# A change to a kernel

A Trainium2 kernel in raw Bass. Each change is traced through the code before it is run; then its result is given, and at the end why.

## The inputs

From the reference program:

~~~python
kernel_name = 'mk_conv_attn_hybrid_d4_conv_nchw128_r2_2c6f0f'
~~~

The reference program's inputs, by name, type and shape:

~~~text
x: float32 [8, 64, 32, 32]
L0_conv_w_theta: float32 [32, 64]
L0_conv_w_phi: float32 [32, 64]
L0_conv_w_g: float32 [32, 64]
L0_conv_w_last: float32 [64, 32]
L1_conv_w_d: float32 [64, 64, 9]
L1_conv_b_d: float32 [64]
L1_conv_w_u: float32 [64, 64, 9]
L1_conv_b_u: float32 [64]
L1_conv_w_r: float32 [64, 64, 9]
L1_conv_b_r: float32 [64]
L1_conv_w_l: float32 [64, 64, 9]
L1_conv_b_l: float32 [64]
L2_attn_Wq: float32 [512, 64]
L2_attn_Wk: float32 [512, 64]
L2_attn_Wv: float32 [512, 64]
L2_attn_Wu: float32 [64, 512]
L2_attn_bu: float32 [64]
L2_ffn_sigma: float32 [16]
L2_ffn_phi: float32 [2048, 16]
L2_ffn_M_u: float32 [4, 3, 64, 64]
L2_ffn_M_phi_plus: float32 [4, 16, 64, 64]
L2_ffn_M_phi_minus: float32 [4, 16, 64, 64]
L2_ffn_log_weights: float32 [4]
L2_ffn_gumbel: float32 [4]
L3_attn_Wq: float32 [64, 64]
L3_attn_bq: float32 [64]
L3_attn_Wk: float32 [64, 64]
L3_attn_bk: float32 [64]
L3_attn_Wv: float32 [64, 64]
L3_attn_bv: float32 [64]
L3_attn_Wo: float32 [64, 64]
L3_attn_bo: float32 [64]
L3_ffn_gate_w: float32 [32, 64]
L3_ffn_gate_b: float32 [32]
L3_ffn_weight1: float32 [32, 65, 256]
L3_ffn_weight2: float32 [32, 257, 64]
~~~

## The kernel

This version passes the check below. Parts that the changes do not touch are left out, as marked.

~~~python
import numpy as np
from contextlib import ExitStack
import concourse.bass as bass
from concourse import mybir
from concourse.alu_op_type import AluOpType as ALU
F32 = mybir.dt.float32
BF16 = mybir.dt.bfloat16
F16 = mybir.dt.float16
ACT = mybir.ActivationFunctionType
AX = mybir.AxisListType
ds = bass.ds
B, C, H, W = 8, 64, 32, 32
T = H * W
P = 2 * C
G = B // 2
HALF = (slice(0, C), slice(C, P))
BANK = 512
TAPS = 9
PAIRS = W // 2
# ... lines 20 to 24 left out
def open_pools(nc, ctx):
    def sb(name, shape, dt=F32):
        return ctx.enter_context(nc.sbuf_tensor(name, shape, dt))
    def pb(name, shape, dt=F32):
        return ctx.enter_context(nc.psum_tensor(name, shape, dt))
    def sem(name):
        return nc.alloc_semaphore(name=name)
    return sb, pb, sem
def setup_stage(nc, m, ins):
    with ExitStack() as ctx:
        sb, pb, sem = open_pools(nc, ctx)
        x_in, w_in, ident_ok, zeroed, const_ok = sem("x_in"), sem("w_in"), sem("ident_ok"), sem("pads_zeroed"), sem("const_ok")
        with nc.Block() as block:
            def load_x(eng, p):
                eng.dma_start(m.x[HALF[p], :, :], ins["x"][p::2].rearrange("g c h w -> c g (h w)")).then_inc(x_in, 16)
            @block.sync
            def _(sp):
                load_x(sp, 0)
                sp.dma_start(m.w_g[:, :], ins["L0_conv_w_g"]).then_inc(w_in, 16)
                sp.dma_start(m.w_last[:, :], ins["L0_conv_w_last"]).then_inc(w_in, 16)
                sp.wait_ge(x_in, 32)
            @block.scalar
            def _(act):
                load_x(act, 1)
                act.dma_start(m.w_theta[:, :], ins["L0_conv_w_theta"]).then_inc(w_in, 16)
                act.dma_start(m.w_phi[:, :], ins["L0_conv_w_phi"]).then_inc(w_in, 16)
                act.wait_ge(w_in, 64)
            @block.gpsimd
            def _(pool):
                nc.gpsimd.memset(m.ident[:, :], 0.0).then_inc(zeroed, 1)
                nc.gpsimd.memset(m.average[:, :], 0.0).then_inc(zeroed, 1)
                pool.wait_ge(zeroed, 2)
                nc.gpsimd.affine_select(out=m.ident[:, :], in_=m.ident[:, :], compare_op=ALU.not_equal, fill=1.0,
                                        base=0, pattern=[[-1, P]], channel_multiplier=1).then_inc(ident_ok, 1)
                nc.gpsimd.memset(m.rows[:, :, :, :], 0.0).then_inc(zeroed, 1)
                for t in (m.lin_q[:, :], m.lin_kv[:, :, :], m.lin_o[:, :]):
                    nc.gpsimd.memset(t, 0.0).then_inc(zeroed, 1)
                pool.wait_ge(zeroed, 6)
# ... lines 63 to 73 left out
def nonlocal_stage(nc, m, extra):
# ... lines 75 to 78 left out
    with ExitStack() as ctx:
        sb, pb, sem = open_pools(nc, ctx)
# ... lines 81 to 89 left out
        probs = [sb(f"probs{i}", [P, T]) for i in range(2)]
# ... lines 91 to 93 left out
        nmax, rsum, rinv = sb("nmax", [P, 4]), sb("rsum", [P, 4]), sb("rinv", [P, 4])
# ... lines 95 to 98 left out
        wl_t, wl_c, fused, fused_c, placed = sem("wl_t"), sem("wl_c"), sem("fused"), sem("fused_c"), sem("x_placed")
        q_ok, z_ok, q_c, z_c, xg_ok, qg_ok, vg_ok = (sem("nl_" + n) for n in ("queries", "values", "queries_taken", "values_taken", "xg", "qg", "vg"))
        s_score, s_max, s_exp, s_tr, s_ta, s_td, s_pv, s_inv, s_wide, s_scale, s_mul, s_add = (sem("nl_" + n) for n in (
# ... lines 102 to 106 left out
        with nc.Block() as block:
# ... lines 108 to 120 left out
            def _(pe):
                pe.sem_inc(s_tr, 4)
                pe.sem_inc(s_pv, 2)
                nc.tensor.transpose(turned[0:C // 2, 0, 0:C], m.w_last[:, :], m.ident[0:C, 0:C]).then_inc(wl_t, 1)
# ... lines 125 to 190 left out
            def _(act):
# ... lines 192 to 195 left out
                nc.scalar.copy(xg[:, :], m.x[:, 0, :]).then_inc(xg_ok, 1)
# ... lines 197 to 201 left out
                def exp(g, i):
                    act.wait_ge(s_max, g * NB + (i + 1))
                    act.wait_ge(s_tr, 2 * (g * NB) + (2 * i + 2))
                    nc.scalar.activation(probs[i % 2][:, :], scores[i % 2][:, :], ACT.Exp, bias=nmax[:, i % 4:i % 4 + 1],
                                         accum_out=rsum[:, i % 4:i % 4 + 1]).then_inc(s_exp, 1)
# ... lines 207 to 210 left out
                def body(g, more):
                    for i in range(NB):
                        take(g, i)
                        if i == 0:
                            act.wait_ge(s_pv, g * NR + 2)
                            nc.scalar.copy(vg[:, :, :], values[:, ds(g * KT, KT), :]).then_inc(vg_ok, 1)
                        for ahead in (i + 1, i + 2) if i % 2 else ():
                            if ahead == NB - 1 and more:
                                act.wait_ge(s_score, g * NB + NB)
                                nc.scalar.copy(xg[:, :], m.x_flat[:, ds(g * T + T, T)]).then_inc(xg_ok, 1)
# ... lines 221 to 228 left out
            def _(dve):
# ... lines 230 to 263 left out
                def add(g, n):
# ... lines 265 to 267 left out
                    nc.vector.tensor_tensor(dst, scaled[:, :].rearrange("p (h a q) -> p h a q", h=8, a=1), dst, ALU.add).then_inc(s_add, 1)
# ... lines 269 to 291 left out
def conv_passes(nc, m, grid, first, tag, extra=None):
    LINES = H
    FWD, BWD = LINES - 1, LINES - 2
    with ExitStack() as ctx:
        sb, pb, sem = open_pools(nc, ctx)
        conv = [pb(f"conv{tag}{k}", [P, BANK])[:, 0:B * PAIRS].rearrange("p (b q) -> p b q", q=PAIRS) for k in range(2)]
        running = [sb(f"running{tag}{k}", [P, B, ROWP]) for k in range(2)]
        added = [sb(f"added{tag}{k}", [P, B, PAIRS]) for k in range(2)]
        fetch_ok, line_ok, conv_ok, saved, padded = (sem(n + tag) for n in ("line_fetched", "line_ready", "conv_ready", "line_saved", "running_padded"))
# ... lines 301 to 310 left out
        with nc.Block() as block:
            @block.tensor
            def _(pe):
                def step(n, odd, wn):
# ... lines 315 to 325 left out
            def _(dve):
                for k in range(2):
                    nc.vector.memset(running[k][:, :, :], 0.0).then_inc(padded, 1)
                dve.wait_ge(padded, 2)
                nc.vector.tensor_copy(running[0][:, :, :], grid[:, 0, :, :]).then_inc(line_ok, 1)
                def step(n, odd, wn):
# ... lines 332 to 334 left out
                    nc.vector.scalar_tensor_tensor(out=running[odd][:, :, PADP:PADP + PAIRS], in0=conv[odd][:, :, :], scalar=m.conv_bias[:, wn:wn + 1],
                                                   in1=added[odd][:, :, :], op0=ALU.add, op1=ALU.max).then_inc(line_ok, 1)
                steps(dve, step)
            @block.scalar
            def _(act):
                act.sem_inc(saved, 1)
                def fetch(line, odd):
                    nc.scalar.copy(added[odd][:, :, :], at(line)).then_inc(fetch_ok, 1)
                def step(n, odd, line, ahead=None):
                    act.wait_ge(line_ok, n + 1)
                    nc.scalar.copy(at(line), running[odd][:, :, PADP:PADP + PAIRS]).then_inc(saved, 1)
# ... lines 346 to 397 left out
def layernorm_stage(nc, m, out_piece, tag, extra=None):
# ... lines 399 to 401 left out
    with ExitStack() as ctx:
        sb, pb, sem = open_pools(nc, ctx)
# ... lines 404 to 408 left out
        cen_ok, sq_ok, var_ok, dev_ok, inv_ok, scaled_ok, back_ok, out_ok = (sem(n + tag) for n in (
            "centred_ready", "square_ready", "var_ready", "dev_ready", "inv_ready", "scaled_ready", "turned_back", "normed_ready"))
        with nc.Block() as block:
# ... lines 412 to 432 left out
            def _(act):
                for u in range(N + AHEAD):
# ... lines 435 to 439 left out
                    if 1 <= u <= N:
                        act.wait_ge(var_ok, u)
                        nc.scalar.activation(dev[:, u - 1, :], var[:, u - 1, :], ACT.Sqrt, bias=m.eps[:, 0:1], scale=1.0 / C).then_inc(dev_ok, 1)
                    if u >= AHEAD:
                        act.wait_ge(back_ok, u - AHEAD + 1)
                        nc.scalar.copy(out_piece(u - AHEAD), back[(u - AHEAD) % 2][:, :].rearrange("p (c n) -> p c n", n=P)).then_inc(out_ok, 1)
            @block.vector
            def _(dve):
                for u in range(N + 1):
                    if u < N:
                        dve.wait_ge(sq_ok, u + 1)
                        nc.vector.tensor_reduce(var[:, u, :], square[u % 2][:, :, :], axis=AX.X, op=ALU.add).then_inc(var_ok, 1)
# ... lines 452 to 464 left out
NW = CHUNK // WINDOW
# ... lines 466 to 485 left out
def window_attention_stage(nc, m):
    HG = HEADS // 4
    NT = HG * NW * 2
    with ExitStack() as ctx:
        sb, pb, sem = open_pools(nc, ctx)
# ... lines 491 to 493 left out
        probs = sb("win_probs", [P, HG, NW, P])
        probs_t = sb("win_probs_t", [P, HG, NW, P])
        heads_t = sb("win_heads_t", [P, HG, NW, P])
        rmax, rsum, rinv = (sb(n, [P, NT]) for n in ("win_max", "win_sum", "win_inv"))
# ... lines 498 to 502 left out
        (win_ok, q_ok, q_act, q_dve, s_ok, xt_ok, xt_c, sub_ok, p_ok, pt_ok, pt_act, pt_dve, z_ok, max_ok, sum_ok, inv_ok, n_ok,
         zt_c, o_ok, o_c) = (sem("w_" + n) for n in (
# ... lines 505 to 516 left out
        with nc.Block() as block:
# ... lines 518 to 532 left out
            def _(pe):
# ... lines 534 to 575 left out
                def output(i):
# ... lines 577 to 580 left out
                    mm.then_inc(o_ok, 1)
                def attend(i, odd):
# ... lines 583 to 585 left out
                    if not (isinstance(i, int) and i == 0):
                        pe.wait_ge(o_c, i)
# ... lines 588 to 609 left out
            def _(act):
# ... lines 611 to 620 left out
                def exps(i):
# ... lines 622 to 624 left out
                    nc.scalar.activation(probs[:, :, :, :], shifted[:, :, :, :], ACT.Exp).then_inc(p_ok, 1)
# ... lines 626 to 628 left out
                def take_heads(i):
                    act.wait_ge(z_ok, i + 1)
                    if not (isinstance(i, int) and i == 0):
                        act.wait_ge(o_ok, i)
# ... lines 633 to 647 left out
            def _(dve):
# ... lines 649 to 653 left out
                def shift(i):
# ... lines 655 to 657 left out
                    if not (isinstance(i, int) and i == 0):
                        dve.wait_ge(p_ok, i)
# ... lines 660 to 664 left out
                def normalise(i):
                    dve.wait_ge(p_ok, i + 1)
                    nc.vector.tensor_reduce(rsum[:, :], probs[:, :, :, :].rearrange("p g w (a n) -> p (g w a) n", a=2), axis=AX.X, op=ALU.add).then_inc(sum_ok, 1)
# ... lines 668 to 670 left out
                    whole = probs[:, :, :, :].rearrange("p g w (a n) -> p (g w a) n", a=2)
# ... lines 672 to 675 left out
                def add(i):
                    dve.wait_ge(o_ok, i + 1)
                    x = m.x_flat[:, ds(i * CHUNK, CHUNK)]
                    nc.vector.scalar_tensor_tensor(out=x, in0=o_ps, scalar=m.win_bias[:, 0:1], in1=x, op0=ALU.add, op1=ALU.add).then_inc(o_c, 1)
                def body(i, odd):
                    if loops(i, 1):
                        shift(i + 1)
                    if loops(i, -1):
                        add(i - 1)
# ... lines 685 to 694 left out
                add(LAST)
FILTERS = 16
SCALES = 4
AR = 3
# ... lines 699 to 708 left out
def spectral_stage(nc, m):
    KP = FILTERS // 2
    with ExitStack() as ctx:
        sb, pb, sem = open_pools(nc, ctx)
        u = sb("sp_u", [P, T])
        apart = sb("sp_apart", [P, 2, AR - 1 + T])
# ... lines 715 to 719 left out
        (u_ok, apart_ok, ut_hi, ut_ok, ut_c, f_ok, f_act, f_dve, mk_ok, mix_ok, ar_ok, o_c, zero, first_ok) = (sem("st_" + n) for n in (
            "u", "apart", "ut_high", "ut", "ut_taken", "filtered", "taken_act", "taken_dve", "mix_in", "mixed", "ar_done", "added", "zeroed", "first"))
        def out_of(lo, cnt, par):
            half, first = lo // (T // 2), lo % (T // 2) // 2
            return o_ps[HALF[par], half, :, first:first + cnt // 2]
        def tokens(piece, i):
            return ut[:, piece, :, 2 * i:2 * i + 2, :, :].rearrange("p b i a c -> p b (i a) c")
        def turned(i):
            return f_ps[i][:, 0:BANK].rearrange("p (i b c) -> p b i c", b=2, c=C)
# ... lines 729 to 736 stand in the diff
            @block.tensor
            def _(pe):
                pe.sem_inc(mix_ok, 2)
                pe.sem_inc(ar_ok, 1)
                pe.wait_ge(first_ok, 1)
                pe.wait_ge(m.table_in, 16 * PIECES16 * FILTERS)
                with pe.Fori(0, G) as g:
                    pe.wait_ge(u_ok, g + 1)
                    pe.wait_ge(f_act, g * (2 * FILTERS) + 2)
                    pe.wait_ge(f_dve, g * (2 * FILTERS) + 2)
                    for i in range(SPANS):
                        for par in range(2):
                            first = SPAN * (SPANS - 1 - i) + 1 - par
                            mm = nc.tensor.transpose(f_ps[i // 2][:, (i % 2) * SPAN + par * P:(i % 2) * SPAN + (par + 1) * P],
                                                     u[:, first:first + SPAN - 1:2], m.ident[:, :])
                        mm.then_inc(ut_ok, 1)
                    pe.wait_ge(apart_ok, g * 2 + 2)
                    pe.wait_ge(o_c, g + 1)
                    opened = set()
                    for tap in range(AR):
                        if tap == AR - 1:
                            pe.wait_ge(ut_c, g * 2 + 2)
                        for seg, (lo, cnt) in enumerate(SEGMENTS):
                            for par in range(2):
                                first = AR - 1 - tap + lo + par
                                bank = (lo // (T // 2), par)
                                mm = nc.tensor.matmul(out_of(lo, cnt, par), m.ar[:, SCALES - 1 - seg, tap * C:(tap + 1) * C],
                                                      apart[:, :, first:first + cnt - 1:2], start=bank not in opened, stop=False, skip_group_check=True)
                                opened.add(bank)
# ... lines 766 to 794 left out
            def _(act):
                act.sem_inc(f_act, 2)
                act.wait_ge(zero, 1)
                with act.Fori(0, G) as g:
                    act.wait_ge(ar_ok, g + 1)
                    source = m.normed[:, ds(g * (T // 128), T // 128), :].rearrange("p n t -> p (n t)")
                    for b in range(2):
                        nc.scalar.copy(apart[HALF[b], b, AR - 1:], source[HALF[b], :]).then_inc(apart_ok, 1)
                    act.wait_ge(ut_ok, g * 4 + 4)
                    for i in range(2):
                        nc.scalar.copy(tokens(0, i), turned(i)).then_inc(ut_hi, 1)
                    with act.Fori(0, KP) as j:
                        for n in range(2):
                            for b in range(2):
                                act.wait_ge(f_ok, g * (2 * FILTERS) + j * 4 + (2 * n + b + 1))
                                if b == 0:
                                    act.wait_ge(mix_ok, g * FILTERS + j * 2 + (n + 1))
# ... lines 812 to 817 stand in the diff
                dve.sem_inc(f_dve, 2)
                dve.sem_inc(o_c, 1)
                with dve.Fori(0, G) as g:
                    for i in range(2):
                        dve.wait_ge(ut_hi, g * 2 + (i + 1))
                        nc.vector.tensor_tensor(tokens(1, i), turned(i), tokens(0, i), ALU.subtract).then_inc(ut_c, 1)
                    with dve.Fori(0, KP) as j:
                        for n in range(2):
                            for b in range(2):
# ... lines 827 to 833 left out
                    for b in range(2):
                        for par in range(2):
                            x = m.x[HALF[b], ds(g, 1), par::2].rearrange("c g (h n) -> c (g h) n", h=2)
                            last = nc.vector.tensor_tensor(x, o_ps[HALF[par], :, b, :], x, ALU.add)
                    last.then_inc(o_c, 1)
# ... lines 839 to 844 left out
def linear_attention_stage(nc, m):
# ... lines 846 to 849 left out
    with ExitStack() as ctx:
        sb, pb, sem = open_pools(nc, ctx)
# ... lines 852 to 861 left out
        (kv_ok, kv_c, ke_ok, mn_ok, phi_ok, s_ok, s_c, ksum, q_ok, qe_ok, pq_ok, v_ok, d_ok, h_ok, t_ok, t_c, o_ok, o_c, ones_ok) = (
            sem("l_" + n) for n in ("kv", "kv_taken", "key_exp", "key_min", "phi_k", "sums", "sums_masked", "key_sums", "q", "q_exp", "phi_q", "heads",
# ... lines 864 to 866 left out
        with nc.Block() as block:
            @block.tensor
            def _(pe):
# ... lines 870 to 875 left out
                def sum_up(u):
                    g = u // 2
                    pe.wait_ge(phi_ok, u + 1)
                    if g >= 2:
                        pe.wait_ge(s_c, g - 1)
# ... lines 881 to 898 left out
                for g in range(G):
                    pe.wait_ge(pq_ok, g + 1)
                    pe.wait_ge(s_c, G)
                    for half in HALVES:
                        if g and half == 0:
                            pe.wait_ge(o_c, 2 * g)
# ... lines 905 to 910 left out
                    for n, half in enumerate(HALVES):
                        pe.wait_ge(h_ok, 2 * g + n + 1)
# ... lines 913 to 917 left out
                    for n, c in enumerate(HALVES):
                        pe.wait_ge(t_c, 2 * g + n + 1)
                        out = big[0][:, 2 * c:2 * c + 2, :].rearrange("p a c -> p (a c)")
                        nc.tensor.matmul(out, m.lin_o[:, :], heads_t[:, c * BANK:(c + 1) * BANK], start=True, stop=True).then_inc(o_ok, 1)
# ... lines 922 to 929 left out
            def _(act):
                for u in range(UNITS):
# ... lines 932 to 934 left out
                    nc.scalar.activation(key_e[u % 2][:, :, :], kv[u % 2][:, :, 0:P], ACT.Exp).then_inc(ke_ok, 1)
                def exp_queries(g):
# ... lines 937 to 939 left out
                    nc.scalar.activation(q_e[g % 2][:, :], q_ps[:, :], ACT.Exp, bias=m.lin_bias[:, 0:1]).then_inc(qe_ok, 1)
                def relu_queries(g):
                    nc.scalar.activation(q_r[g % 2][:, :], q_ps[:, :], ACT.Relu, bias=m.lin_bias[:, 0:1]).then_inc(qe_ok, 1)
                exp_queries(0)
                relu_queries(0)
                for g in range(G):
                    if g + 1 < G:
                        exp_queries(g + 1)
                    for n, half in enumerate(HALVES):
                        act.wait_ge(t_ok, 2 * g + n + 1)
                        if g:
                            act.wait_ge(o_ok, 2 * g - 1 + n)
                        nc.scalar.copy(heads_t[:, half * BANK:(half + 1) * BANK], s_ps[half][:, :]).then_inc(t_c, 1)
# ... lines 953 to 955 left out
            def _(dve):
                def take_keys(u):
# ... lines 958 to 960 left out
                    nc.vector.tensor_tensor(kv[u % 2][:, :, 0:2 * P], big[u % 2][:, :, :],
                                            m.lin_rows[:, :, :].rearrange("p a (b c) -> p b (a c)", b=1).to_broadcast([P, HT4, 2 * P]), ALU.add).then_inc(kv_c, 1)
                def phi_keys(u):
                    dve.wait_ge(mn_ok, u + 1)
                    nc.vector.scalar_tensor_tensor(out=kv[u % 2][:, :, 0:P], in0=kv[u % 2][:, :, 0:P], scalar=0.0, in1=key_e[u % 2][:, :, :],
                                                   op0=ALU.max, op1=ALU.add).then_inc(phi_ok, 1)
                def mask(g):
                    dve.wait_ge(s_ok, 2 * g + 2)
                    nc.vector.tensor_tensor(sums[:, g, 0:P], s_ps[g % 2][:, 0:P], m.lin_mask[:, :], ALU.mult).then_inc(ksum, 1)
                    nc.vector.tensor_scalar(sums[:, g, P:P + NH], m.lin_mask[:, ::HEAD_DIM], s_ps[g % 2][:, P:P + 1], None, ALU.mult).then_inc(s_c, 1)
                def phi_queries(g):
                    dve.wait_ge(qe_ok, 2 * g + 2)
                    nc.vector.scalar_tensor_tensor(out=q_e[g % 2][:, :], in0=q_e[g % 2][:, :], scalar=1.0, in1=q_r[g % 2][:, :],
                                                   op0=ALU.min, op1=ALU.add).then_inc(pq_ok, 1)
# ... lines 975 to 983 left out
                for g in range(G):
                    for n, half in enumerate(HALVES):
                        part = inv[:, half * HT4:(half + 1) * HT4, :]
                        dve.wait_ge(v_ok, 2 * g + n + 1)
                        nc.vector.tensor_scalar(part, big[half][:, :, P:P + NH], m.eps[:, 0:1], None, ALU.add).then_inc(d_ok, 1)
# ... lines 989 to 993 left out
                        nc.vector.tensor_tensor(heads[:, half * HT4:(half + 1) * HT4, :].rearrange("p t (h d) -> p t h d", d=HEAD_DIM),
                                                big[half][:, :, 0:P].rearrange("p t (h d) -> p t h d", d=HEAD_DIM),
                                                part.to_broadcast([P, HT4, NH, HEAD_DIM]), ALU.mult).then_inc(h_ok, 1)
                    if g + 1 < G:
                        phi_queries(g + 1)
                    for n, c in enumerate(HALVES):
                        dve.wait_ge(o_ok, 2 * g + n + 1)
                        x = m.x_flat[:, g * T + c * BANK:g * T + (c + 1) * BANK]
                        nc.vector.scalar_tensor_tensor(out=x, in0=big[0][:, 2 * c:2 * c + 2, :].rearrange("p a c -> p (a c)"), scalar=m.lin_bias[:, 1:2], in1=x,
                                                       op0=ALU.add, op1=ALU.add).then_inc(o_c, 1)
EXPERTS = 32
HIDDEN = 256
HT = HIDDEN // P
TOP = 8
STRIP = 32
STRIPS = P // STRIP
GROUPS = EXPERTS // STRIPS
QUADS = B // 4
# ... lines 1012 to 1021 stand in the diff
        kept_t = [sb(f"ex_kept_t{q}", [P, TILES, P]) for q in range(QUADS)]
        xt = sb("ex_xt", [P, G, TILES, P])
        top = [sb(f"ex_top{q}", [P, TOP]) for q in range(QUADS)]
        stat = sb("ex_stat", [P, QUADS, 4])
        pooled = sb("ex_pooled", [C + 1, EXPERTS, STRIP])
        hidden = sb("ex_hidden", [P, GROUPS, HIDDEN])
        hidden_t = sb("ex_hidden_t", [P, GROUPS, HT, STRIPS, B])
        made = sb("ex_made", [C, B, EXPERTS])
        spread = sb("ex_spread", [P, G, P])
        l_ps = [pb(f"ex_l{q}", [P, T]) for q in range(QUADS)]
        t_ps = [pb(f"ex_t{q}", [P, BANK]) for q in range(2)]
# ... lines 1033 to 1048 stand in the diff
                        sp.dma_start(out[2 * g + p].rearrange("c h w -> c (h w)"), m.x[HALF[p], g, :]).then_inc(done, 16)
                sp.wait_ge(done, 16 * B)
            @block.gpsimd
            def _(pool):
                nc.gpsimd.memset(gate_t[:, :], 0.0).then_inc(zeroed, 1)
                nc.gpsimd.memset(spread[:, :, :], 0.0).then_inc(zeroed, 1)
                nc.gpsimd.memset(pooled[:, :, :], 0.0).then_inc(zeroed, 1)
                pool.wait_ge(zeroed, 3)
# ... lines 1057 to 1065 stand in the diff
                    if n == 1:
                        pe.wait_ge(g_c, 2)
                        for gg in range(G):
                            for c in range(2):
                                mm = nc.tensor.matmul(l_ps[gg // 2][(gg % 2) * C:(gg % 2 + 1) * C, c * BANK:(c + 1) * BANK], gate_t[:, :],
                                                      m.normed[:, gg * 8 + c * 4:gg * 8 + c * 4 + 4, :].rearrange("p n t -> p (n t)"), start=True, stop=True)
                            mm.then_inc(l_ok, 1)
                    if n >= 2:
                        pe.wait_ge(x_c, n - 1)
                    for t in range(4):
                        mm = nc.tensor.transpose(t_ps[n % 2][:, t * P:(t + 1) * P], m.normed[:, g * 8 + half * 4 + t, :], m.ident[:, :])
                    mm.then_inc(x_t, 1)
                pe.wait_ge(x_c, 2 * G)
                for q in range(QUADS):
                    pe.wait_ge(keep_ok, q + 1)
                    for half in range(2):
                        if q:
                            pe.wait_ge(k_c, half + 1)
                        for t in range(4):
                            tile = half * 4 + t
                            mm = nc.tensor.transpose(t_ps[half][:, t * P:(t + 1) * P], kept[q][:, tile * P:(tile + 1) * P], m.ident[:, :])
                        mm.then_inc(k_t, 1)
                for g in range(G):
                    if g % 2 == 0:
                        pe.wait_ge(k_c, g + 2)
                    for t in range(TILES):
                        mm = nc.tensor.matmul(b_ps[:, g * P:(g + 1) * P], xt[:, g, t, :], kept_t[g // 2][:, t, :], start=(t == 0), stop=(t == TILES - 1))
                    mm.then_inc(p_ok, 1)
                pe.wait_ge(p_c, B)
                pe.wait_ge(m.ex_in, 16 * 3)
                for q in range(GROUPS):
                    for e in range(STRIPS):
                        mm = nc.tensor.matmul(h_ps[q // 4][e * STRIP:(e + 1) * STRIP, q % 4, :], pooled[:, q * STRIPS + e, :], m.ex_w1[:, q * STRIPS + e, :],
                                              start=True, stop=True, skip_group_check=True)
                    if q % 4 == 3:
                        mm.then_inc(h_ok, 1)
                for n in range(GROUPS // 2):
                    pe.wait_ge(h_c, n // 2 + 1)
                    if n >= 2:
                        pe.wait_ge(ht_c, n - 1)
                    for k in range(4):
                        mm = nc.tensor.transpose(t_ps[n % 2][:, k * P:(k + 1) * P], hidden[:, 2 * n + k // 2, (k % 2) * P:(k % 2 + 1) * P], m.ident[:, :])
                    mm.then_inc(ht_ok, 1)
                pe.wait_ge(ht_c, GROUPS // 2)
                for e in range(0, EXPERTS, 2):
                    for t in range(HT):
                        for p in range(2):
                            mm = nc.tensor.matmul(b_ps[HALF[p], e // 2 * B:(e // 2 + 1) * B], m.ex_w2[:, e + p, t, :],
                                                  hidden_t[:, (e + p) // STRIPS, t, (e + p) % STRIPS, :], start=(t == 0), stop=(t == HT - 1), skip_group_check=True)
                mm.then_inc(m_ok, 1)
                pe.wait_ge(m_c, 2)
                for q in range(QUADS):
                    mm = nc.tensor.transpose(a_ps[:, q * C:(q + 1) * C], made[:, 4 * q:4 * q + 4, :].rearrange("c b e -> c (b e)"), m.ident[0:C, 0:C])
                mm.then_inc(s_t, 1)
                pe.wait_ge(s_c, B)
                for g in range(G):
                    for c in range(2):
                        n = 2 * g + c
                        if n >= 2:
                            pe.wait_ge(o_c, n - 1)
# ... lines 1126 to 1138 stand in the diff
                        nc.scalar.copy(kept_t[q][:, half * 4:half * 4 + 4, :], t_ps[half][:, :].rearrange("p (t c) -> p t c", c=P)).then_inc(k_c, 1)
                for n in range(2):
                    act.wait_ge(h_ok, n + 1)
                    nc.scalar.activation(hidden[:, 4 * n:4 * n + 4, :], h_ps[n], ACT.Gelu).then_inc(h_c, 1)
            @block.vector
            def _(dve):
                dve.wait_ge(g_t, 1)
                dve.wait_ge(zeroed, 4)
# ... lines 1147 to 1156 stand in the diff
                for q in range(QUADS):
                    def link(ins_):
                        nonlocal n
                        n += 1
                        ins_.then_inc(step, 1)
                        dve.wait_ge(step, n)
                    dve.wait_ge(e_ok, q + 1)
                    link(nc.vector.reciprocal(stat[:, q, 2:3], stat[:, q, 1:2]))
                    link(nc.vector.tensor_scalar(probs[q][:, :], probs[q][:, :], stat[:, q, 2:3], None, ALU.mult))
                    link(nc.vector.max(top[q][:, :], probs[q][:, :]))
                    link(nc.vector.match_replace(kept[q][:, :], top[q][:, :], probs[q][:, :], 0.0))
                    nc.vector.tensor_tensor(kept[q][:, :], probs[q][:, :], kept[q][:, :], ALU.subtract).then_inc(keep_ok, 1)
                dve.wait_ge(p_ok, G)
                for g in range(G):
                    for p in range(2):
                        b = 2 * g + p
                        src = b_ps[HALF[p], g * P + (b % 4) * EXPERTS:g * P + (b % 4 + 1) * EXPERTS]
                        nc.vector.tensor_copy(pooled[0:C, :, b], src).then_inc(p_c, 1)
                for n in range(GROUPS // 2):
                    dve.wait_ge(ht_ok, n + 1)
                    nc.vector.tensor_copy(hidden_t[:, 2 * n:2 * n + 2, :, :, :].rearrange("p q t e b -> p (q t) e b"),
                                          t_ps[n % 2][:, :].rearrange("p (k e b) -> p k e b", k=4, e=STRIPS)[:, :, :, 0:B]).then_inc(ht_c, 1)
                dve.wait_ge(m_ok, 1)
                for p in range(2):
                    nc.vector.tensor_tensor(made[:, :, p::2].rearrange("c b e -> c e b"), b_ps[HALF[p], 0:B * EXPERTS // 2].rearrange("c (e b) -> c e b", b=B),
                                            b2_t[:, p::2].to_broadcast([C, EXPERTS // 2, B]), ALU.add).then_inc(m_c, 1)
                dve.wait_ge(s_t, 1)
                for b in range(B):
                    rows = slice((b % 4) * EXPERTS, (b % 4 + 1) * EXPERTS)
                    nc.vector.tensor_copy(spread[rows, b // 2, (b % 2) * C:(b % 2 + 1) * C], a_ps[rows, (b // 4) * C:(b // 4 + 1) * C]).then_inc(s_c, 1)
                for n in range(2 * G):
                    dve.wait_ge(o_ok, n + 1)
                    x = m.x_flat[:, n * BANK:(n + 1) * BANK]
                    nc.vector.tensor_tensor(x, t_ps[n % 2][:, :], x, ALU.add).then_inc(o_c, 1)
def expert_load(nc, m, ins, eng):
    eng.dma_start(m.ex_w1[:, :, :], ins["L3_ffn_weight1"].rearrange("e d h -> d e h")).then_inc(m.ex_in, 16)
# ... lines 1193 to 1205 stand in the diff
    raw.sigma = sb("sigma", [FILTERS, 2])
    raw.logits, raw.gumbel = sb("pick_logits", [P, SCALES]), sb("pick_gumbel", [P, SCALES])
    return raw
def weight_loads(m, raw, ins, sp):
    def load(dst, src):
        sp.dma_start(dst, src).then_inc(m.w_in, 16)
    def column(name):
        return ins[name].rearrange("(c a) -> c a", a=1)
# ... lines 1214 to 1220 stand in the diff
    for dst, n in ((raw.wq, "Wq"), (raw.wk, "Wk"), (raw.wv, "Wv")):
        load(dst[:, :, :], ins["L2_attn_" + n].rearrange("(h e) c -> e h c", h=HEADS))
    load(raw.wu[:, :], ins["L2_attn_Wu"])
    load(raw.sigma[:, 0:1], column("L2_ffn_sigma"))
    load(raw.logits[:, :], row("L2_ffn_log_weights", SCALES))
    load(raw.gumbel[:, :], row("L2_ffn_gumbel", SCALES))
    for p in range(2):
        cols = slice(p * C, (p + 1) * C)
        load(m.win_bias[HALF[p], 0:1], column("L2_attn_bu"))
        load(m.ar[HALF[p], :, :].rearrange("d i (k e) -> d (i k) e", e=C), ins["L2_ffn_M_u"].rearrange("i k d e -> d (i k) e"))
        load(m.lin_q[HALF[p], cols], ins["L3_attn_Wq"])
        load(m.lin_kv[HALF[p], 0, cols], ins["L3_attn_Wk"])
        load(m.lin_kv[HALF[p], 1, cols], ins["L3_attn_Wv"])
        load(m.lin_o[HALF[p], cols], ins["L3_attn_Wo"])
        load(m.lin_bias[HALF[p], 0:1], column("L3_attn_bq"))
# ... lines 1236 to 1241 stand in the diff
def weights_stage(nc, m, raw, phi_rows):
    with ExitStack() as ctx:
        sb, pb, sem = open_pools(nc, ctx)
        NP = TAPS + 2
        padded = sb("conv_padded", [C, 4, NP, C])
        wut = sb("win_wut", [C, HEADS, C])
        mask = sb("win_mask", [P, KEYS])
        phi_n = sb("phi_n", [FILTERS, T])
        phi_t = sb("phi_t", [FILTERS, PIECES16, PHI_ROW], F16)
# ... lines 1251 to 1256 left out
        (t_ok, t_c, qk_ok, vo_ok, mk, phi_ok, sig_ok, row_ok, exp_ok, step, pstep, diag_ok, gain_ok, pad_ok, turned_ok, taken, rows_out) = (sem("ws_" + n) for n in (
            "wut", "wut_taken", "qk", "vo", "mask_step", "phi_turned", "sigma", "rows", "exp", "pick_step", "phi_step", "diag", "gain",
            "taps_padded", "taps_turned", "taps_taken", "phi_rows_out"))
        with nc.Block() as block:
            @block.sync
            def _(sp):
                sp.wait_ge(row_ok, 3)
                sp.dma_start(phi_rows, phi_t[:, :, :]).then_inc(rows_out, 16)
                sp.wait_ge(rows_out, 16)
            @block.scalar
            def _(act):
# ... lines 1268 to 1274 stand in the diff
                for n in range(4):
                    act.wait_ge(turned_ok, n + 1)
                    nc.scalar.copy(m.toeplitz[:, n, :, :], turned[:, :, :, :].rearrange("p s a c -> p s (a c)")).then_inc(taken, 1)
                act.wait_ge(step, 2)
                nc.scalar.activation(m.soft[:, :], raw.logits[:, :], ACT.Exp, bias=col[:, 0:1], accum_out=col[:, 1:2]).then_inc(exp_ok, 1)
            @block.gpsimd
            def _(pool):
                nc.gpsimd.memset(m.win_x[:, :, :, :], 0.0)
                blocks = m.lin_mask[:, :].rearrange("p (h d) -> p h d", d=HEAD_DIM)
# ... lines 1284 to 1303 left out
            def _(pe):
                pe.wait_ge(m.w_in, 16 * LOADS)
                for n in range(T // P):
                    mm = nc.tensor.transpose(phi_ps[:, n * P:(n + 1) * P], raw.phi[:, n, :], m.ident[:, :])
                mm.then_inc(phi_ok, 1)
                for h in range(HEADS):
                    mm = nc.tensor.transpose(wut_ps[0:C, h, :], raw.wu[:, h * C:(h + 1) * C], m.ident[0:C, 0:C])
                mm.then_inc(t_ok, 1)
                for p in range(2):
                    for h in range(HEADS):
                        mm = nc.tensor.matmul(qk_ps[HALF[p], h, :], raw.wq[:, h, :], raw.wk[:, h, :], start=True, stop=True)
                mm.then_inc(qk_ok, 1)
                pe.wait_ge(t_c, 1)
                for p in range(2):
                    for h in range(HEADS):
                        mm = nc.tensor.matmul(vo_ps[HALF[p], h, :], raw.wv[:, h, :], wut[:, h, :], start=True, stop=True)
                mm.then_inc(vo_ok, 1)
                pe.wait_ge(pad_ok, 6)
                for n in range(4):
                    if n:
                        pe.wait_ge(taken, n)
                    for s in range(SHIFTS):
                        for po in range(2):
                            first = 2 * s - po + 1
                            mm = nc.tensor.transpose(turned[:, s, po, :], padded[:, n, first:first + 2, :].rearrange("o t i -> o (t i)"), m.ident[0:C, 0:C])
# ... lines 1329 to 1332 left out
            def _(dve):
                for edge in (0, NP - 1):
                    nc.vector.memset(padded[:, :, edge, :], 0.0).then_inc(pad_ok, 1)
                nc.vector.memset(ones[:, :], 1.0).then_inc(diag_ok, 1)
                nc.vector.memset(phi_t[:, :, 0:SPAN], 0.0).then_inc(row_ok, 1)
                done, filters_done = [0], [0]
                def link(ins_):
                    done[0] += 1
                    ins_.then_inc(step, 1)
                    dve.wait_ge(step, done[0])
# ... lines 1343 to 1346 left out
                dve.wait_ge(m.w_in, 16 * LOADS)
                link(nc.vector.tensor_tensor(raw.logits[:, :], raw.logits[:, :], raw.gumbel[:, :], ALU.add))
# ... lines 1349 to 1362 left out
                link_phi(nc.vector.tensor_tensor(size[:, 3:4], size[:, 0:1], raw.sigma[:, 0:1], ALU.mult))
                nc.vector.tensor_scalar(diag[:, :], m.ident[0:FILTERS, 0:FILTERS], size[:, 3:4], None, ALU.mult).then_inc(diag_ok, 1)
# ... lines 1365 to 1376 left out
def spectral_mixing(nc, m, block, step):
    @block.gpsimd
    def _(pool):
        done = [0]
        def link(ins_):
            done[0] += 1
            ins_.then_inc(step, 1)
            pool.wait_ge(step, done[0])
        pick, free, weights, gains = m.pick[:, 0, :], m.pick[:, 1, :], m.pick[:, 2:4, :], m.gains
        link(nc.gpsimd.tensor_scalar(pick, m.soft[:, :], m.best[:, :], None, ALU.is_equal))
        link(nc.gpsimd.tensor_scalar(free, pick, -1.0, 1.0, ALU.mult, ALU.add))
# ... lines 1388 to 1391 left out
        link(nc.gpsimd.tensor_tensor(weights[:, 0, :], pick, m.soft[:, :], ALU.add))
        link(nc.gpsimd.tensor_scalar(weights[HALF[0], 1, :], weights[HALF[0], 0, :], 1.0, None, ALU.mult))
        link(nc.gpsimd.tensor_scalar(weights[HALF[1], 1, :], weights[HALF[1], 0, :], -1.0, None, ALU.mult))
        for i in range(SCALES):
# ... lines 1396 to 1398 left out
            if i:
                link(nc.gpsimd.tensor_tensor(m.ar[:, i, :], m.ar[:, i, :], m.ar[:, i - 1, :], ALU.add))
        pool.wait_ge(m.mats_in, 64)
        for sign, mats in ((0, m.plus), (1, m.minus)):
            for i in range(SCALES):
                by_filter = mats[:, i, :].rearrange("p (k e) -> p k e", e=C)
                link(nc.gpsimd.tensor_tensor(by_filter, by_filter, gains[:, sign, i, :].to_broadcast([P, FILTERS, C]), ALU.mult))
                if i:
                    link(nc.gpsimd.tensor_tensor(mats[:, i, :], mats[:, i, :], mats[:, i - 1, :], ALU.add))
        for i in range(SCALES):
            for par, op in ((0, ALU.add), (1, ALU.subtract)):
                nc.gpsimd.tensor_tensor(m.mix[:, :, i, par, :], m.plus[:, i, :].rearrange("p (k e) -> p k e", e=C),
                                        m.minus[:, i, :].rearrange("p (k e) -> p k e", e=C), op)
def hankel_load(nc, m, phi_rows, sp):
    for piece in range(PIECES16):
        for k in range(FILTERS):
            src = bass.AP(phi_rows.tensor, (k * PIECES16 + piece) * PHI_ROW + SPAN - 2 * (P - 1), [[2, P], [1, T]])
            sp.dma_start(m.hankel[:, piece, k, :], src).then_inc(m.table_in, 16)
def hybrid_program(nc, ins, out):
    with ExitStack() as whole:
        sb, pb, sem = open_pools(nc, whole)
        m = Memory()
        m.x = sb("x", [P, G, T])
        m.x_flat = m.x[:, :, :].rearrange("p g t -> p (g t)")
        m.ident, m.ident_bf = sb("ident", [P, P]), sb("ident_bf", [P, P], BF16)
        m.average, m.centre, m.eps = sb("average", [P, P]), sb("centre", [P, P]), sb("eps", [P, 1])
        m.win_qk, m.win_vo = sb("win_qk", [P, HEADS, P]), sb("win_vo", [P, HEADS, P])
        m.win_x, m.win_mask, m.win_bias = sb("win_x", [P, NW, 2, KEYS]), sb("win_maskb", [P, BANK], BF16), sb("win_bias", [P, 1])
# ... lines 1427 to 1432 stand in the diff
            sb, pb, sem = open_pools(nc, ctx)
            m.rows, m.cols = sb("rows", [P, H, B, ROWP]), sb("cols", [P, W, B, ROWP])
            m.toeplitz, m.conv_bias = sb("toeplitz", [P, 4, SHIFTS, P]), sb("conv_bias", [P, 4])
            m.w_theta, m.w_phi, m.w_g = sb("w_theta", [C // 2, C]), sb("w_phi", [C // 2, C]), sb("w_g", [C // 2, C])
            m.w_last = sb("w_last", [C, C // 2])
            m.plus, m.minus = (sb("m_" + n, [P, SCALES, FILTERS * C]) for n in ("plus", "minus"))
            m.soft, m.best, m.pick = sb("pick_soft", [P, SCALES]), sb("pick_best", [P, 1]), sb("pick_weights", [P, 4, SCALES])
            m.gain, m.gains = sb("filter_gain", [P, FILTERS]), sb("filter_gains", [P, 2, SCALES, FILTERS])
            raw = raw_weights(nc, ctx)
            mixing_step = sem("mixing_step")
            def loads(block):
                @block.sync
                def _(sp):
                    weight_loads(m, raw, ins, sp)
            setup_stage(nc, m, ins)
            nonlocal_stage(nc, m, loads)
            weights_stage(nc, m, raw, phi_rows)
# ... lines 1450 to 1453 left out
        with ExitStack() as late:
            sb, pb, sem = open_pools(nc, late)
            m.normed = sb("normed", [P, G * T // 128, 128])
            with ExitStack() as filters:
                sb, pb, sem = open_pools(nc, filters)
                m.hankel = sb("hankel", [P, PIECES16, FILTERS, T], F16)
                with ExitStack() as ctx:
                    sb, pb, sem = open_pools(nc, ctx)
                    m.pieces = sb("pieces", [P, CHUNKS, PIECE])
                    window_norm_stage(nc, m, lambda nc, m, sp: hankel_load(nc, m, phi_rows, sp))
# ... lines 1464 to 1466 left out
            with ExitStack() as ctx:
                sb, pb, sem = open_pools(nc, ctx)
                m.ex_w1, m.ex_w2 = sb("ex_w1", [C + 1, EXPERTS, HIDDEN]), sb("ex_w2", [P, EXPERTS, HT, C])
                with nc.Block() as block:
                    @block.sync
                    def _(sp):
                        expert_load(nc, m, ins, sp)
# ... lines 1474 to 1476 left out
                expert_stage(nc, m, ins, out)
def kernel(**inputs):
# ... lines 1479 to 1481 left out
    arrays, ins = {}, {}
    for name in inputs:
        a = np.ascontiguousarray(inputs[name])
        arrays["in_" + name] = a
        ins[name] = nc.dram_tensor("in_" + name, a.shape, mybir.dt.from_np(a.dtype), kind="ExternalInput").ap()
    out = nc.dram_tensor("out_0", (B, C, H, W), F32, kind="ExternalOutput").ap()
    hybrid_program(nc, ins, out)
    r = run_bass_kernel_spmd(nc, [arrays], core_ids=[0])
    return r.results[0]["out_0"]
~~~

## The check

Each version is built for the chip and then run in the instruction-level simulator with its race detector on. The run must end, and the outputs must be finite and agree with the reference within bounds. A version can fail by a data race, a semaphore race, a deadlock, NaN or inf, wrong values, a read of memory that it has not written, or a refusal by the build. The simulator fills memory that was never written with NaN and refuses most reads of bytes that still belong to an earlier tile.

## Change 1, to the kernel above

~~~diff
--- before.py
+++ after.py
@@ -729,8 +729,6 @@
         with nc.Block() as block:
             @block.gpsimd
             def _(pool):
-                nc.gpsimd.memset(apart[:, :, :], 0.0).then_inc(zero, 1)
-                pool.wait_ge(zero, 1)
                 with pool.Fori(0, G) as g:
                     pool.wait_ge(ar_ok, g + 1)
                     nc.gpsimd.tensor_copy(u[:, ::-1], m.normed[:, ds(g * (T // 128), T // 128), :].rearrange("p n t -> p (n t)")).then_inc(u_ok, 1)
@@ -812,6 +810,7 @@
                                 nc.scalar.copy(sums[n][HALF[1], b, 1:T], f_ps[b][HALF[1], 0:T - 1]).then_inc(f_act, 1)
             @block.vector
             def _(dve):
+                nc.vector.memset(apart[:, :, :], 0.0).then_inc(zero, 1)
                 for n in range(2):
                     last = nc.vector.memset(sums[n][HALF[1], :, 0:1], 0.0)
                 last.then_inc(first_ok, 1)
@@ -1012,10 +1011,7 @@
 def expert_stage(nc, m, ins, out):
     with ExitStack() as ctx:
         sb, pb, sem = open_pools(nc, ctx)
-        gate = sb("gate_w", [EXPERTS, C])
         gate_t = sb("gate_t", [P, 2 * EXPERTS])
-        gate_b = sb("gate_b", [P, 1])
-        b2 = sb("ex_b2", [EXPERTS, C])
         b2_t = sb("ex_b2_t", [C, EXPERTS])
         logits = [sb(f"ex_logits{q}", [P, T]) for q in range(QUADS)]
         probs = [sb(f"ex_probs{q}", [P, T]) for q in range(QUADS)]
@@ -1033,16 +1029,13 @@
         a_ps, b_ps = pb("ex_a", [P, BANK]), pb("ex_b", [P, BANK])
         h_ps = [l_ps[k][:, :].rearrange("p (q h) -> p q h", h=HIDDEN) for k in range(2)]
         kept = logits
-        (w_in, g_t, g_c, zeroed, l_ok, x_t, x_c, lg_ok, mx_ok, e_ok, step, keep_ok, k_t, k_c, p_ok, p_c, h_ok, h_c, ht_ok, ht_c, m_ok, m_c, s_t, s_c, o_ok, o_c, done, b_c) = (
-            sem("e_" + n) for n in ("w_in", "gate_turned", "gate_taken", "zeroed", "logits", "x_turned", "x_taken", "lg", "max", "exp", "step", "kept", "kept_turned",
+        EXP_AT = (4, 7)
+        (g_t, g_c, zeroed, l_ok, x_t, x_c, lg_ok, mx_ok, e_ok, step, keep_ok, k_t, k_c, p_ok, p_c, h_ok, h_c, ht_ok, ht_c, m_ok, m_c, s_t, s_c, o_ok, o_c, done, b_c) = (
+            sem("e_" + n) for n in ("gate_turned", "gate_taken", "zeroed", "logits", "x_turned", "x_taken", "lg", "max", "exp", "step", "kept", "kept_turned",
                                     "kept_taken", "pooled", "pooled_taken", "hidden", "gelu", "hidden_turned", "hidden_taken", "made", "made_taken", "spread_turned", "spread", "out", "added", "stored", "b2"))
         with nc.Block() as block:
             @block.sync
             def _(sp):
-                sp.dma_start(gate[:, :], ins["L3_ffn_gate_w"]).then_inc(w_in, 16)
-                for q in range(4):
-                    sp.dma_start(gate_b[q * EXPERTS:(q + 1) * EXPERTS, :], ins["L3_ffn_gate_b"].rearrange("(e a) -> e a", a=1)).then_inc(w_in, 16)
-                sp.dma_start(b2[:, :], ins["L3_ffn_weight2"][:, HIDDEN, :]).then_inc(w_in, 16)
                 for g in range(G):
                     sp.wait_ge(o_c, 2 * g + 2)
                     for p in range(2):
@@ -1057,9 +1050,8 @@
                 nc.gpsimd.memset(pooled[C:C + 1, :, :], 1.0).then_inc(zeroed, 1)
             @block.tensor
             def _(pe):
-                pe.wait_ge(w_in, 96)
                 for p in range(2):
-                    mm = nc.tensor.transpose(a_ps[0:C, p * EXPERTS:(p + 1) * EXPERTS], (gate, b2)[p][:, :], m.ident[0:EXPERTS, 0:EXPERTS])
+                    mm = nc.tensor.transpose(a_ps[0:C, p * EXPERTS:(p + 1) * EXPERTS], (m.gate, m.ex_b2)[p][:, :], m.ident[0:EXPERTS, 0:EXPERTS])
                 mm.then_inc(g_t, 1)
                 for n in range(G * 2):
                     g, half = n // 2, n % 2
@@ -1126,13 +1118,15 @@
                         nc.tensor.matmul(t_ps[n % 2][:, :], spread[:, g, :], kept[g // 2][:, c * BANK:(c + 1) * BANK], start=True, stop=True).then_inc(o_ok, 1)
             @block.scalar
             def _(act):
+                def exp(q):
+                    act.wait_ge(mx_ok, q + 1)
+                    nc.scalar.activation(probs[q][:, :], logits[q][:, :], ACT.Exp, bias=stat[:, q, 0:1], accum_out=stat[:, q, 1:2]).then_inc(e_ok, 1)
                 for n in range(2 * G):
                     g, half = n // 2, n % 2
+                    if n in EXP_AT:
+                        exp(EXP_AT.index(n))
                     act.wait_ge(x_t, n + 1)
                     nc.scalar.copy(xt[:, g, half * 4:half * 4 + 4, :], t_ps[n % 2][:, :].rearrange("p (t c) -> p t c", c=P)).then_inc(x_c, 1)
-                for q in range(QUADS):
-                    act.wait_ge(mx_ok, q + 1)
-                    nc.scalar.activation(probs[q][:, :], logits[q][:, :], ACT.Exp, bias=stat[:, q, 0:1], accum_out=stat[:, q, 1:2]).then_inc(e_ok, 1)
                 for q in range(QUADS):
                     for half in range(2):
                         act.wait_ge(k_t, 2 * q + half + 1)
@@ -1147,10 +1141,9 @@
                 for p in range(2):
                     nc.vector.tensor_copy(gate_t[HALF[p], p * EXPERTS:(p + 1) * EXPERTS], a_ps[0:C, 0:EXPERTS]).then_inc(g_c, 1)
                 nc.vector.tensor_copy(b2_t[:, :], a_ps[0:C, EXPERTS:2 * EXPERTS]).then_inc(b_c, 1)
-                dve.wait_ge(w_in, 96)
                 for q in range(QUADS):
                     dve.wait_ge(l_ok, 2 * q + 2)
-                    nc.vector.tensor_scalar(logits[q][:, :], l_ps[q][:, :], gate_b[:, 0:1], None, ALU.add).then_inc(lg_ok, 1)
+                    nc.vector.tensor_scalar(logits[q][:, :], l_ps[q][:, :], m.gate_b[:, 0:1], None, ALU.add).then_inc(lg_ok, 1)
                     dve.wait_ge(lg_ok, q + 1)
                     nc.vector.tensor_reduce(stat[:, q, 0:1], logits[q][:, :], axis=AX.X, op=ALU.max, negate=True).then_inc(mx_ok, 1)
                 n = 0
@@ -1193,13 +1186,13 @@
     for t in range(HT):
         eng.dma_start(m.ex_w2[:, :, t, :], ins["L3_ffn_weight2"][:, t * P:(t + 1) * P, :].rearrange("e h o -> h e o")).then_inc(m.ex_in, 16)
 TINY = 1e-30
-LOADS = 40
+LOADS = 46
 class RawWeights:
     pass
 def raw_weights(nc, ctx):
     sb, pb, sem = open_pools(nc, ctx)
     raw = RawWeights()
-    raw.conv = sb("conv_raw", [C, 4, C * TAPS])
+    raw.conv = sb("conv_raw", [P, 2, C * TAPS])
     raw.wq, raw.wk, raw.wv = (sb(n, [C, HEADS, C]) for n in ("win_wq", "win_wk", "win_wv"))
     raw.wu = sb("win_wu", [C, HEADS * C])
     raw.phi = sb("phi_in", [P, T // P, FILTERS])
@@ -1214,7 +1207,7 @@
     def row(name, n):
         return ins[name].rearrange("(a c) -> a c", a=1).to_broadcast([P, n])
     for n, name in enumerate(("d", "u", "r", "l")):
-        load(raw.conv[:, n, :], ins["L1_conv_w_" + name].rearrange("o i k -> o (i k)"))
+        load(raw.conv[HALF[n // 2], n % 2, :], ins["L1_conv_w_" + name].rearrange("o i k -> o (i k)"))
         for p in range(2):
             load(m.conv_bias[HALF[p], n:n + 1], column("L1_conv_b_" + name))
     load(raw.phi[:, :, :], ins["L2_ffn_phi"][0:T, :].rearrange("(n p) k -> p n k", p=P))
@@ -1236,6 +1229,10 @@
         load(m.lin_bias[HALF[p], 1:2], column("L3_attn_bo"))
         load(m.lin_rows[:, 0, cols], row("L3_attn_bk", C))
         load(m.lin_rows[:, 1, cols], row("L3_attn_bv", C))
+    load(m.gate[:, :], ins["L3_ffn_gate_w"])
+    for q in range(STRIPS):
+        load(m.gate_b[q * EXPERTS:(q + 1) * EXPERTS, :], column("L3_ffn_gate_b"))
+    load(m.ex_b2[:, :], ins["L3_ffn_weight2"][:, HIDDEN, :])
     for p in range(2):
         for dst, n in ((m.plus, "M_phi_plus"), (m.minus, "M_phi_minus")):
             sp.dma_start(dst[HALF[p], :, :].rearrange("d i (k e) -> d (i k) e", e=C), ins["L2_ffn_" + n].rearrange("i k d e -> d (i k) e")).then_inc(m.mats_in, 16)
@@ -1268,7 +1265,7 @@
                 act.wait_ge(m.w_in, 16 * LOADS)
                 act.wait_ge(pad_ok, 2)
                 for n in range(4):
-                    nc.scalar.copy(padded[:, n, 1:NP - 1, :], raw.conv[:, n, :].rearrange("o (i k) -> o k i", k=TAPS)).then_inc(pad_ok, 1)
+                    nc.scalar.copy(padded[:, n, 1:NP - 1, :], raw.conv[HALF[n // 2], n % 2, :].rearrange("o (i k) -> o k i", k=TAPS)).then_inc(pad_ok, 1)
                 nc.scalar.activation(raw.sigma[:, 1:2], raw.sigma[:, 0:1], ACT.Sqrt).then_inc(sig_ok, 1)
                 act.wait_ge(sig_ok, 1)
                 nc.scalar.activation(raw.sigma[:, 0:1], raw.sigma[:, 1:2], ACT.Sqrt).then_inc(sig_ok, 1)
@@ -1427,6 +1424,7 @@
         m.mix, m.ar = sb("mix", [P, FILTERS, SCALES, 2, C]), sb("ar", [P, SCALES, AR * C])
         m.lin_q, m.lin_o, m.lin_kv = sb("lin_q", [P, P]), sb("lin_o", [P, P]), sb("lin_kv", [P, 2, P])
         m.lin_bias, m.lin_rows, m.lin_mask = sb("lin_bias", [P, 2]), sb("lin_rows", [P, 2, P]), sb("lin_mask", [P, P])
+        m.gate, m.gate_b, m.ex_b2 = sb("gate_w", [EXPERTS, C]), sb("gate_b", [P, 1]), sb("ex_b2", [EXPERTS, C])
         m.w_in, m.mats_in, m.table_in, m.ex_in = sem("weights_in"), sem("mats_in"), sem("table_in"), sem("ex_in")
         phi_rows = nc.dram_tensor("phi_rows", (FILTERS, PIECES16, PHI_ROW), F16).ap()
         with nc.cleanup_on_exit(), ExitStack() as ctx:
~~~

### Trace

1. Hunks, in order.
- spectral_stage, pool: the `apart` memset and the pool wait on `zero` go.
- spectral_stage, vector: `apart` memset enters, still incrementing `zero` by 1.
- expert_stage allocations: `gate`, `gate_b`, `b2` go.
- expert_stage semaphores: `w_in` goes, `EXP_AT` enters, six DMAs go.
- expert tensor: wait `w_in` 96 goes; operands become `m.gate`, `m.ex_b2`.
- expert scalar: the Exp calls move inside the `xt` loop, at n = 4 and 7.
- expert vector: wait `w_in` 96 goes; `m.gate_b` is read.
- `LOADS` 40 to 46; `raw.conv` becomes `[P, 2, C * TAPS]`; its load and its reader are re-indexed.
- weight_loads: six new loads on `m.w_in`.
- hybrid_program: `m.gate`, `m.gate_b`, `m.ex_b2` are allocated.

2. `apart`. Does every toucher follow the new memset? ACT does `act.wait_ge(zero, 1)` before its Fori, then writes `apart[HALF[b], b, AR - 1:]`. At g=0 its two copies bring `apart_ok` to 2, at g=3 to 8. PE reads `apart` after `pe.wait_ge(apart_ok, g * 2 + 2)`, that is 2, 4, 6, 8. The zero columns 0 and 1 and the other half-blocks are written by DVE only; DVE to `zero` to ACT to `apart_ok` to PE orders them. The shape is legal for VectorE: one fp32 output in SBUF.

3. Did the removed pool wait guard anything else? The next pool instruction waits `ar_ok`, writes `u` and reads `m.normed`; neither touches `apart`. PE starts `ar_ok` at 1 by `sem_inc`, so trip 0 runs. DVE's neighbours are two `sums` memsets on other bytes, ending in `first_ok`. DVE waits for nothing before the memset, so ACT's wait on `zero` cannot close a cycle. The pool wait protected only the memset, and that chain now runs through ACT.

4. Load count. The "d,u,r,l" loop gives 4 × (1+2) = 12; phi 13; wq, wk, wv 16; wu 17; sigma 18; logits 19; gumbel 20. Each p adds win_bias, ar, lin_q, two lin_kv, lin_o, two lin_bias and two lin_rows: 10, so 40 in all. The additions are gate 1, gate_b `STRIPS` = 128/32 = 4, and ex_b2 1, making 46. Waits become 16 × 46 = 736, which only full completion of every load reaches. The Trainium skill's DMA page says only the full count means the data has landed; 736 is the full count. The plus/minus loads go to `mats_in`, not here.

5. Who writes `m.gate`, `m.gate_b` and `m.ex_b2` before the expert reads? The SP queue in `weight_loads`, called through `loads` in the nonlocal block. ACT, PE and DVE each do `wait_ge(m.w_in, 16 * LOADS)` in weights_stage, long before expert_stage. The PE reader (transpose) and the DVE reader (`tensor_scalar` with `m.gate_b[:, 0:1]`) therefore each have the wait in their own earlier stream. The four gate_b pieces cover partitions 0-31, 32-63, 64-95 and 96-127: all 128 rows. The tensors belong to the outermost stack, so no later pool takes their bytes. `column` gives the same [32, 1] view as the removed rearrange.

6. `raw.conv`. n=0 goes to partitions 0-63, index 0; n=1 to 0-63, index 1; n=2 to 64-127, index 0; n=3 to 64-127, index 1. The four regions are disjoint and cover the tensor. The ACT reader uses the same `HALF[n // 2], n % 2`, so each tap set comes back under its own n. `[64, 576]` rearranged "o (i k) -> o k i" is [64, 9, 64], matching `padded[:, n, 1:NP - 1, :]` with NP = 11.
Is an input at partition 64 with an output at partition 0 legal on ScalarE? Each operand carries its own start address by the skill's SBUF page, with 64 channels on both sides and quadrant starts. The DVE copy of `a_ps[0:C]` into `gate_t[HALF[1]]` moves halves likewise. For ScalarE the page states no ban; no printed line refutes legality, so a small risk stays.

7. Semaphore tuple. Targets from g_t to b_c count 27. The strings from "gate_turned" to "b2" also count 27: ten through "step", ten through "made", seven more. Names and targets pair as before with the first of each removed. No printed use of the local `w_in` remains.

8. Exp placement: can ACT at n=4 block the producer of `mx_ok`? DVE needs `g_t`, `zeroed` 4, then `l_ok` 2 and 4. PE raises `l_ok` four times at n=1, before its first `x_c` wait at n=2, and needs only `g_c` 2 from DVE. So `mx_ok` reaches 2 without any ACT result. At n=4, ACT has copied 0 to 3 (`x_c`=4); PE at n=5 waits `x_c` 4 and passes, and n=6 waits 5, given after exp(0). At n=7, exp(1) waits `mx_ok` 2; PE needs no further `x_c` for n=7 (it waits 6, met by copies 0-5). Finally `pe.wait_ge(x_c, 8)` is met. There is no cycle.

9. Does the earlier exp race with DVE? exp(0) reads `logits[0]` and `stat[:, 0, 0:1]` after `mx_ok` 1, itself incremented by the reduce that wrote the statistic; the reduce followed `lg_ok` 1. DVE may then be writing `logits[1]` and `stat[:, 1, 0:1]`: other bytes. `kept = logits`, but match_replace on q follows `e_ok` q+1, so exp(q) has finished reading. `e_ok` increments in order 1, 2. In PSUM, ACT reads only `t_ps` here, while DVE reads `l_ps`; these are separate tensors of whole banks. `EXP_AT.index` gives 0 and 1, covering QUADS = 2. A kept transpose cannot overwrite a live `t_ps`, since PE waits `x_c` 8 first.

10. Does the removed DVE wait on the DMAs leave `b2_t` or `gate_t` exposed? That wait followed external DMAs and ordered nothing between DVE instructions. `a_ps` reads still follow `g_t`.

11. Space. `raw.conv` falls from 9216 to 4608 bytes per partition during the early stages. Stages between gain about 516 bytes (256 + 4 + 256) for the moved tensors, and expert_stage is unchanged in sum. The total cannot be formed from the printed sizes, so a tight hankel or window stage remains possible, though unsupported.

12. The riskiest new access is PE's unguarded read of `m.gate`, closed by `pe.wait_ge(m.w_in, 16 * LOADS)` with 46 loads counted. Behind it stand the half-shifted ScalarE copy and the 516 added bytes. No step found a fault, so a pass is expected.

Verdict before the run: it passes the check (chance of passing: 86 in 100).

### Result

The version passed the check.

## Why change 1 passed

A near version was refused by the build:

~~~text
AssertionError: ran out of SBUF while allocating tensor rsum (dt.float32[128, 4]); need 16B, have 16B (base=229328, top=229344)
  line 1486, in kernel: hybrid_program(nc, ins, out)
  line 1446, in hybrid_program: nonlocal_stage(nc, m, loads)
  line 94, in nonlocal_stage: nmax, rsum, rinv = sb("nmax", [P, 4]), sb("rsum", [P, 4]), sb("rinv", [P, 4])
  line 27, in sb: return ctx.enter_context(nc.sbuf_tensor(name, shape, dt))
~~~

From that version to this one:

~~~diff
--- before.py
+++ after.py
@@ -1193,5 +1193,5 @@
     sb, pb, sem = open_pools(nc, ctx)
     raw = RawWeights()
-    raw.conv = sb("conv_raw", [C, 4, C * TAPS])
+    raw.conv = sb("conv_raw", [P, 2, C * TAPS])
     raw.wq, raw.wk, raw.wv = (sb(n, [C, HEADS, C]) for n in ("win_wq", "win_wk", "win_wv"))
     raw.wu = sb("win_wu", [C, HEADS * C])
@@ -1208,5 +1208,5 @@
         return ins[name].rearrange("(a c) -> a c", a=1).to_broadcast([P, n])
     for n, name in enumerate(("d", "u", "r", "l")):
-        load(raw.conv[:, n, :], ins["L1_conv_w_" + name].rearrange("o i k -> o (i k)"))
+        load(raw.conv[HALF[n // 2], n % 2, :], ins["L1_conv_w_" + name].rearrange("o i k -> o (i k)"))
         for p in range(2):
             load(m.conv_bias[HALF[p], n:n + 1], column("L1_conv_b_" + name))
@@ -1266,5 +1266,5 @@
                 act.wait_ge(pad_ok, 2)
                 for n in range(4):
-                    nc.scalar.copy(padded[:, n, 1:NP - 1, :], raw.conv[:, n, :].rearrange("o (i k) -> o k i", k=TAPS)).then_inc(pad_ok, 1)
+                    nc.scalar.copy(padded[:, n, 1:NP - 1, :], raw.conv[HALF[n // 2], n % 2, :].rearrange("o (i k) -> o k i", k=TAPS)).then_inc(pad_ok, 1)
                 nc.scalar.activation(raw.sigma[:, 1:2], raw.sigma[:, 0:1], ACT.Sqrt).then_inc(sig_ok, 1)
                 act.wait_ge(sig_ok, 1)
~~~

The place most likely to break was SBUF space in `nonlocal_stage`. `m.gate`, `m.gate_b` and `m.ex_b2` are now allocated on the outermost stack, so they are live through every stage. They take 256 + 4 + 256 = 516 bytes per partition, before any rounding.

`raw = raw_weights(nc, ctx)` stands before `nonlocal_stage(nc, m, loads)`, so `raw.conv` is live there too. As `[C, 4, C * TAPS]` it takes 4 × 576 × 4 = 9216 bytes on each partition and names only 64 of them. As `[P, 2, C * TAPS]` it takes 4608. The stage is thus 4092 bytes smaller than in the passing kernel.

The near version differs only in the three lines on `raw.conv`. Its build stopped at `rsum`: "need 16B, have 16B (base=229328, top=229344)". The message does not say why an exact fit is refused; rounding is likely.

The rule that decides comes from the message: what is live together must fit below `top`. The Bass notes add that fewer than 128 partitions still reserve the bytes on all 128. The load and the copy both use `raw.conv[HALF[n // 2], n % 2, :]`, so each tap set is read where it was written.

The trace in hindsight. The forecast was right. Step 11 came nearest to the real risk: it recorded `raw.conv` falling from 9216 to 4608 bytes and a growth of 516, both correct. It did not net them for `nonlocal_stage` (4608 − 516 = 4092 saved) and looked to "a tight hankel or window stage", while the near version's message shows the tight stage was `nonlocal_stage`. Step 12 ranked a read of `m.gate` as riskiest. The recounts hold: 12 + 8 + 20 + 6 = 46 loads, 16 × 46 = 736, and 27 names for 27 semaphores.

The result settles two doubts for the build and simulator: the 516 bytes fit in the later stages, and the step 6 copy from partitions 64 to 127 is accepted. A chip run is not run. Step 11 left the total open because allocations are left out.

To carry over. When a change moves tensors to an outer scope, net their bytes per partition against what shrinks, in each stage where both are live. A tensor on 64 partitions costs its full row on all 128, so folding it onto 128 halves the cost if every load and reader uses the same fold.
